# A change to a kernel

A Trainium2 kernel in raw Bass. Each change is traced through the code before it is run; then its result is given, and at the end why.

## The inputs

From the reference program:

~~~python
kernel_name = 'mk_decoder_postln_d1_seqx_r8_07e46f'
~~~

The reference program's inputs, by name, type and shape:

~~~text
x: float32 [4, 256, 256]
ctx_1024: float32 [4, 256, 128]
L0_attn_w_qkv: float32 [6144, 256]
L0_attn_w_o: float32 [256, 2048]
L0_xattn_Wq: float32 [128, 128]
L0_xattn_bq: float32 [128]
L0_xattn_Wk: float32 [128, 128]
L0_xattn_bk: float32 [128]
L0_ffn_weight: float32 [256, 256]
L0_ffn_gate_w: float32 [8, 256]
L0_ffn_A_w: float32 [8, 16, 256]
L0_ffn_B_w: float32 [8, 256, 16]
~~~

## The kernel

This version passes the check below. Parts that the changes do not touch are left out, as marked.

~~~python
from contextlib import ExitStack
import concourse.bass as bass
from concourse import mybir
F32 = mybir.dt.float32
F32R = mybir.dt.float32r
ALU = mybir.AluOpType
ACT = mybir.ActivationFunctionType
AX = mybir.AxisListType
P = 128
BATCH, SEQ, DM = 4, 256, 256
HEADS, HD, WINDOW = 16, 128, 64
CTX = 128
EXPERTS, RANK = 8, 16
LORA_ALPHA = 16.0
EPS = 1e-5
SCALE = float(HD) ** -0.5
TOK = BATCH * SEQ
KT = DM // P
TILES = TOK // P
GROUPS = HEADS // 2
SLOTS = 4
HALVES = BATCH // 2
PASS = GROUPS * 2 // SLOTS
UNITS = HALVES * PASS * SLOTS
LAST_IT = HALVES * PASS - 1
PAIR = 2 * SEQ
S0 = SEQ // 2
S1 = SEQ - WINDOW
SW = S0 + S1
FW = DM + EXPERTS + EXPERTS * RANK
PIECE = 512
QK_H0, QK_H1, WV, WO = range(4)
WARM_UP = 13
LOADED = 16
def build(nc, x_nat, x_T, ctx_T, w_qk, w_v, w_o, cross_wT, ffn_T, lora_bT,
          rope_cos, rope_sin, score_mask, identity, below, out):
    ctx = ExitStack()
    with ctx:
        def sb(name, shape, dt=F32):
            return ctx.enter_context(nc.sbuf_tensor(name, shape, dt))
        def bank(name):
            return ctx.enter_context(nc.psum_tensor(name, [P, 512], F32))
        def sem(name):
            return ctx.enter_context(nc.semaphore(name))
        x_hi = sb("x_hi", [P, KT, TOK], F32R)
        x_lo = sb("x_lo", [P, KT, TOK], F32R)
        acc = sb("acc", [P, TILES, DM])
        stage = sb("stage", [P, 4, PIECE])
        ff_sb = sb("ff_sb", [P, 2, 2, FW])
        lora = sb("lora", [P, 2, 2, PAIR // 2])
        qk_hi = sb("qk_hi", [P, 2, 2, KT, HD], F32R)
        qk_lo = sb("qk_lo", [P, 2, 2, KT, HD], F32R)
        v_hi = sb("v_hi", [P, KT, HEADS * HD], F32R)
        v_lo = sb("v_lo", [P, KT, HEADS * HD], F32R)
# ... lines 55 to 66 left out
        mix_T = sb("mix_T", [P, BATCH, 2, SEQ])
        cosT = sb("cosT", [P, PAIR])
        sinT = sb("sinT", [P, PAIR])
        mask = sb("mask", [P, SW])
        ident = sb("ident", [P, P])
        cross_w = sb("cross_w", [P, 2 * CTX + 2])
        xq_w, xk_w, xbias = cross_w[:, 0:CTX], cross_w[:, CTX:2 * CTX], cross_w[:, 2 * CTX:]
        ffn_w = sb("ffn_w", [P, KT, FW])
        lora_b = sb("lora_b", [P, DM])
        tri = sb("tri", [P, EXPERTS * EXPERTS])
        nmin = sb("nmin", [P, 2, 2])
        carrier = sb("carrier", [1, 2 * SLOTS])
        rsum = sb("rsum", [P, 2, 2])
        rinv = sb("rinv", [P, 2, 2])
        xmax = sb("xmax", [P, BATCH, 2])
        xsum = sb("xsum", [P, BATCH, 2])
        xinv = sb("xinv", [P, BATCH, 2])
        stats = sb("stats", [P, TILES, 6])
        moments = sb("moments", [P, 3, TILES, 2])
        veps = sb("veps", [P, 3, TILES])
        rstd = sb("rstd", [P, 3, TILES])
        power = sb("power", [P, 2])
        nlmax = sb("nlmax", [P, TILES])
        lexp = sb("lexp", [P, TILES, EXPERTS])
        before = sb("before", [P, TILES, EXPERTS, 2, EXPERTS])
        rank = sb("rank", [P, TILES * EXPERTS])
        chosen = sb("chosen", [P, TILES, EXPERTS])
        gsum = sb("gsum", [P, TILES])
        ginv = sb("ginv", [P, TILES])
        x_first = rope[:, 0:2, :]
        x_second = energy[:, 0:2, :, :].rearrange("p a b n -> p a (b n)")
        ctx_sb = kr[:, :, :].rearrange("p a n -> p (a n)")
        flat_vals = vals[:, :, :, :, :].rearrange("p a b c n -> p (a b c n)")
        xq_sb, xk_sb = flat_vals[:, 0:TOK], flat_vals[:, TOK:2 * TOK]
        def x1_T(part):
            i, n = part
            return energy[:, i // 2 % 2, :, i % 2 * P:(i % 2 + n) * P]
        def x2_T(part):
            i, n = part
            return energy[:, 2 + i // 2 % 2, :, i % 2 * P:(i % 2 + n) * P]
        def ff(part):
            i, n = part
            return ff_sb[:, i // 2 % 2, i % 2:i % 2 + n, :]
        def lora_t(part):
            i, n = part
            return lora[:, 0, i // 2 % 2, i % 2 * P:(i % 2 + n) * P].rearrange("p (m n) -> p m n", n=P)
        def lora_tT(part):
            i, n = part
            return lora[:, 1, i // 2 % 2, i % 2 * P:(i % 2 + n) * P]
        def rows(part):
            i, n = part
            return acc[:, i:i + n, :]
        def residual_in_bank(part):
            return part[0] >= 4
        def end(part):
            return part[0] + part[1]
# ... lines 123 to 127 left out
        last_banks_T = [bank_t[0], bank_t[1], bank_t[0], bank_t[1]]
        bank_y = dict(zip(range(4, TILES), last_banks))
        bank_x1T = {0: bank_t[1], 2: bank_t[1]} | dict(zip(range(4, TILES), last_banks_T))
        bank_xm = {0: bank_q, 2: bank_q} | bank_y
        bank_x2T = {0: bank_t[0], 2: bank_k} | dict(zip(range(4, TILES), last_banks_T))
        bank_ff = {0: bank_s, 2: [bank_q, bank_k]} | {i: [bank_x2T[i]] for i in range(4, TILES)}
        bank_lT = {0: bank_t[0], 2: bank_k} | dict(zip(range(4, TILES), last_banks_T))
        bank_f = {0: bank_q, 2: bank_q} | bank_y
        ctx_in = [sem(f"ctx_in{i}") for i in range(2)]
        xT_in, tab_in, ffn_in = (sem(n) for n in ("xT_in", "tab_in", "ffn_in"))
        piece_in = [sem(f"piece_in{i}") for i in range(4)]
        hi_done = [sem(f"hi_done{i}") for i in range(4)]
        lo_done = [sem(f"lo_done{i}") for i in range(4)]
        xhi_done, x_split = sem("xhi_done"), sem("x_split")
        xT2_in = sem("xT2_in")
        zeroed = sem("zeroed")
        xproj_ready, xproj_copied = sem("xproj_ready"), sem("xproj_copied")
        energy_ready, xmax_done, xexp_done, xinv_done, energy_done = (
            sem(n) for n in ("energy_ready", "xmax_done", "xexp_done", "xinv_done", "energy_done"))
        mix_ready, mix_copied = sem("mix_ready"), sem("mix_copied")
        q_ready, k_ready, v_ready, v_copied = (sem(n) for n in ("q_ready", "k_ready", "v_ready", "v_copied"))
        q_scaled, k_scaled, q_rotated, k_rotated = (
            sem(n) for n in ("q_scaled", "k_scaled", "q_rotated", "k_rotated"))
        scores_ready, masked_done, exp_done, rinv_done, probs_done = (
            sem(n) for n in ("scores_ready", "masked_done", "exp_done", "rinv_done", "probs_done"))
        t_ready, t_copied, o_ready = sem("t_ready"), sem("t_copied"), sem("o_ready")
        head_hi_done, head_done = sem("head_hi_done"), sem("head_done")
        last_y_ready = sem("last_y_ready")
        y_ready, y_added = sem("y_ready"), sem("y_added")
        ln_moments = [sem(f"ln_moments{i}") for i in range(3)]
        ln_stats, ln_veps = sem("ln_stats"), sem("ln_veps")
        ln_rstd = [sem(f"ln_rstd{i}") for i in range(3)]
        x1_done, x1T_ready, x1T_copied = sem("x1_done"), sem("x1T_ready"), sem("x1T_copied")
        xm_ready, x2_summed, x2_done, x2T_ready, x2T_copied = (
            sem(n) for n in ("xm_ready", "x2_summed", "x2_done", "x2T_ready", "x2T_copied"))
        ff_ready, ff_copied, base_done, lmax_done, lexp_done, gate_step, lora_done = (
            sem(n) for n in ("ff_ready", "ff_copied", "base_done", "lmax_done", "lexp_done", "gate_step",
                             "lora_done"))
        lT_ready, lT_copied, f_ready, x3_summed, x3_done = (
            sem(n) for n in ("lT_ready", "lT_copied", "f_ready", "x3_summed", "x3_done"))
        out_done = sem("out_done")
        loop_half = [0]
        def back(it, slot, n):
            turns, slot = divmod(slot - n, SLOTS)
            return (it + turns if turns else it), slot
        def present(it, slot, n):
            return not isinstance(it, int) or 0 <= SLOTS * it + slot - n < UNITS
        def first(it):
            return isinstance(it, int) and it == 0
        def half_of(it):
            return it // PASS if isinstance(it, int) else loop_half[0]
        def group_of(it, slot):
            return it * 2 + (slot // 2 - GROUPS * half_of(it))
        def wait(eng, semaphore, it, slot, each, plus):
            value = it * (each * SLOTS) + (each * slot + plus)
            if not isinstance(value, int) or value > 0:
                eng.wait_ge(semaphore, value)
        def wait_piece(eng, semaphore, it, slot, each=1):
            eng.wait_ge(semaphore, it * (2 * each) + each * (slot // 2 + 1))
        def all_steps(eng, step):
            for slot in range(SLOTS):
                step(0, slot)
            loop_half[0] = 0
            with eng.Fori(1, PASS) as it:
                for slot in range(SLOTS):
                    step(it, slot)
            for slot in range(SLOTS):
                step(PASS, slot)
            loop_half[0] = 1
            with eng.Fori(PASS + 1, 2 * PASS - 1) as it:
                for slot in range(SLOTS):
                    step(it, slot)
            for slot in range(SLOTS):
                step(LAST_IT, slot)
        B0, B1 = (0, 2), (2, 2)
        T4, T5, T6, T7 = ((i, 1) for i in range(4, TILES))
        def first_of_second_half(it, slot):
            return isinstance(it, int) and it == PASS and slot == 0
        def last(it, slot, n):
            return isinstance(it, int) and it == LAST_IT and slot == n
        def staged(piece):
            if piece == WV:
                return stage[:, piece, :].rearrange("p (k n) -> p k n", k=KT)
            return stage[:, piece, :]
        def weight_part(piece, it, slot, part):
            if piece == WV:
                return (v_hi, v_lo)[part][:, :, bass.ds(group_of(it, slot) * (2 * HD), 2 * HD)]
            if piece == WO:
                return (o_hi, o_lo)[part][:, bass.ds(group_of(it, slot) * (2 * DM), 2 * DM)]
            return (qk_hi, qk_lo)[part][:, piece, :, :, :].rearrange("p a k n -> p (a k n)")
        block = ctx.enter_context(nc.Block())
        @block.sync
        def _(sp):
            def load(piece, n, g):
                src = (w_qk[g, :, 0:PIECE], w_qk[g, :, PIECE:2 * PIECE], w_v[g, :, :], w_o[g, :, :])[piece]
                if not isinstance(n, int) or n:
                    sp.wait_ge(lo_done[piece], n)
                sp.dma_start(stage[:, piece, :], src).then_inc(piece_in[piece], 16)
            sp.dma_start(ctx_sb[:, 0:PAIR], ctx_T[:, 0:PAIR]).then_inc(ctx_in[0], 16)
            sp.dma_start(cross_w[:, :], cross_wT).then_inc(ctx_in[0], 16)
            sp.dma_start(ctx_sb[:, PAIR:2 * PAIR], ctx_T[:, PAIR:2 * PAIR]).then_inc(ctx_in[1], 16)
            sp.dma_start(x_first, x_T[:, :, 0:PAIR]).then_inc(xT_in, 16)
            load(QK_H0, 0, 0)
            sp.dma_start(cosT[:, :], rope_cos).then_inc(tab_in, 16)
            sp.dma_start(sinT[:, :], rope_sin).then_inc(tab_in, 16)
            load(QK_H1, 0, 0)
            load(WV, 0, 0)
            sp.dma_start(mask[:, :], score_mask).then_inc(tab_in, 16)
            sp.dma_start(ident[:, :], identity).then_inc(tab_in, 16)
            load(WO, 0, 0)
            sp.dma_start(acc[:, :, :], x_nat).then_inc(y_added, LOADED)
            sp.dma_start(ffn_w[:, :, :], ffn_T).then_inc(ffn_in, 16)
            sp.dma_start(lora_b[:, :], lora_bT).then_inc(ffn_in, 16)
            sp.dma_start(tri[:, :], below).then_inc(ffn_in, 16)
            load(QK_H0, 1, 1)
            load(QK_H1, 1, 1)
            load(WV, 1, 1)
            sp.wait_ge(mix_ready, BATCH)
            sp.dma_start(x_second, x_T[:, :, PAIR:2 * PAIR]).then_inc(xT2_in, 16)
            load(QK_H0, 2, 2)
            load(WO, 1, 1)
            with sp.Fori(2, GROUPS - 1) as n:
                load(QK_H1, n, n)
                load(WV, n, n)
                load(QK_H0, n + 1, n + 1)
                load(WO, n, n)
            load(QK_H1, GROUPS - 1, GROUPS - 1)
            load(WV, GROUPS - 1, GROUPS - 1)
            load(QK_H0, GROUPS, 0)
            load(WO, GROUPS - 1, GROUPS - 1)
            with sp.Fori(0, GROUPS - 1) as g:
                load(QK_H1, g + GROUPS, g)
                load(QK_H0, g + (GROUPS + 1), g + 1)
            load(QK_H1, 2 * GROUPS - 1, GROUPS - 1)
            for part in (B0, B1, T4, T5, T6, T7):
                sp.wait_ge(x3_done, end(part))
                sp.dma_start(out[:, part[0]:end(part), :], rows(part)).then_inc(out_done, 16)
            sp.wait_ge(out_done, 16 * 6)
        @block.tensor
        def _(pe):
            def three_passes(dst, w, x, first, last):
                for n, (a, b) in enumerate(((0, 0), (0, 1), (1, 0))):
                    mm = pe.matmul(dst, w[a], x[b], start=first and n == 0, stop=last and n == 2)
                return mm
            def project(dst, what, it, slot):
                pair, j = half_of(it), slot % 2
                for k in range(KT):
                    mm = three_passes(dst[:, :], (qk_hi[:, j, what, k, :], qk_lo[:, j, what, k, :]),
                                      (x_hi[:, k, pair * PAIR:(pair + 1) * PAIR],
                                       x_lo[:, k, pair * PAIR:(pair + 1) * PAIR]), k == 0, k == KT - 1)
                return mm
            def q_project(it, slot):
                wait_piece(pe, lo_done[slot % 2], it, slot)
                wait(pe, q_scaled, it, slot, 1, 0)
                project(bank_q, 0, it, slot).then_inc(q_ready, 1)
            def k_project(it, slot):
                wait(pe, k_scaled, it, slot, 1, 0)
                project(bank_k, 1, it, slot).then_inc(k_ready, 1)
            def v_project(it, slot):
                if half_of(it) == 0:
                    wait_piece(pe, lo_done[WV], it, slot)
                if first(it):
                    wait(pe, v_copied, it, slot, 1, 0)
                else:
                    wait(pe, y_added, it, slot, 1, LOADED - 3)
                for m in range(2):
# ... lines 294 to 300 left out
            def scores(it, slot):
                wait(pe, q_rotated, it, slot, 1, 1)
                wait(pe, k_rotated, it, slot, 1, 1)
                q, k = qr[:, slot % 2, :], kr[:, slot % 2, :]
                for b in range(2):
                    wait(pe, masked_done, it, slot, 2, b - 1)
                    o = b * SEQ
                    pe.matmul(bank_s[b][:, 0:S0], q[:, o:o + P], k[:, o:o + P], start=True, stop=True)
                    pe.matmul(bank_s[b][:, S0:SW], q[:, o + P:o + SEQ], k[:, o + WINDOW:o + SEQ],
                              start=True, stop=True).then_inc(scores_ready, 1)
            def transposes(it, slot):
                for b in range(2):
                    wait(pe, probs_done, it, slot, 2, b + 1)
                    wait(pe, t_copied, it, slot, 2, b - 1)
                    t, p = bank_t[b], probs[:, b, :]
                    pe.transpose(t[:, 0:P], p[:, 0:P], ident[:, :])
                    pe.transpose(t[:, P:P + WINDOW], p[0:WINDOW, P:2 * P], ident[0:WINDOW, 0:WINDOW])
                    pe.transpose(t[:, P + WINDOW:SW], p[:, 2 * P:3 * P], ident[:, :]).then_inc(t_ready, 1)
# ... lines 319 to 330 left out
            def add_residual(part, bank, stop):
                return pe.matmul(bank[:, 0:DM], ident[:, :], acc[:, part[0], :], start=False, stop=stop)
            def last_out_project(part):
                i = part[0]
                pe.wait_ge(head_done, UNITS)
                c = (i - 4) * P
                for j in range(2):
                    o = ((GROUPS - 1) * 2 + j) * DM
                    mm = three_passes(bank_y[i][:, 0:DM],
                                      (head_hi[:, 2 + j, c:c + P], head_lo[:, 2 + j, c:c + P]),
                                      [w[:, o:o + DM] for w in (o_hi, o_lo)], j == 0, False)
                pe.wait_ge(y_added, LOADED + UNITS - 5 + i // 2)
                add_residual(part, bank_y[i], True).then_inc(last_y_ready, 1)
            def out_project(it, slot):
                pair, b = divmod(slot, 2)
# ... lines 346 to 348 left out
                if present(it, slot, -3):
                    wait(pe, v_copied, *back(it, slot, -3), 1, 1)
                else:
                    wait(pe, y_added, it, slot, 1, LOADED)
                for m in range(2):
# ... lines 354 to 360 left out
            def step(it, slot):
                if last(it, slot, 2):
                    pe.wait_ge(x2_summed, end(B0))
                if first_of_second_half(it, slot):
                    pe.wait_ge(x_split, 2)
                q_project(it, slot)
                k_project(it, slot)
                if last(it, slot, 1):
                    x1_transposes(B0)
                if last(it, slot, 3):
                    x1_transposes(B1)
                    lora_transposes(B0)
                if last(it, slot, 2):
                    x2_transposes(B0)
                if first(it) and slot == 0:
                    cross_energy()
# ... lines 377 to 380 left out
                if last(it, slot, 2):
                    pe.wait_ge(masked_done, 2 * (UNITS - 3))
                    feed_forward(B0)
                if last(it, slot, 1):
                    pe.wait_ge(x1T_copied, end(B0))
                if last(it, slot, 3):
                    pe.wait_ge(x1T_copied, end(B1))
                    pe.wait_ge(lT_copied, end(B0))
                if present(it, slot, 2):
                    transposes(*back(it, slot, 2))
                if first(it) and slot == 1:
                    pe.wait_ge(mix_copied, BATCH)
                if last(it, slot, 1):
                    pe.wait_ge(q_scaled, UNITS - 2)
                    cross_mix(B0)
                if last(it, slot, 2):
                    pe.wait_ge(ff_copied, end(B0))
                if last(it, slot, 3):
                    pe.wait_ge(q_scaled, UNITS)
                    lora_add(B0)
                if present(it, slot, 1):
                    scores(*back(it, slot, 1))
# ... lines 403 to 406 left out
            def cross_project():
                for n in range(4):
                    pe.wait_ge(ctx_in[n // 2], (32, 16)[n // 2])
                    w, o = (xq_w, xk_w)[n % 2], (n // 2) * PAIR
                    pe.matmul(proj_bank[n][:, :], w[:, :], ctx_sb[:, o:o + PAIR],
                              start=True, stop=True).then_inc(xproj_ready, 1)
            def cross_energy():
                pe.wait_ge(xproj_copied, 4)
                for b in range(BATCH):
                    for m in range(2):
                        o = b * SEQ
                        mm = pe.matmul(proj_bank[b][:, m * SEQ:(m + 1) * SEQ],
                                       xq_sb[:, o + m * P:o + (m + 1) * P], xk_sb[:, o:o + SEQ],
                                       start=True, stop=True)
                    mm.then_inc(energy_ready, 1)
            def cross_transposes():
                pe.wait_ge(tab_in, 64)
                for b in range(BATCH):
                    pe.wait_ge(energy_done, b + 1)
                    for k in range(2):
                        for m in range(2):
                            c = k * SEQ + m * P
                            mm = pe.transpose(proj_bank[b][:, c:c + P], energy[:, b, m, k * P:(k + 1) * P],
                                              ident[:, :])
                    mm.then_inc(mix_ready, 1)
            def transpose_part(part, dst):
                i, n = part
                for k in range(KT):
                    for m in range(n):
                        c = (k * n + m) * P
                        mm = pe.transpose(dst[:, c:c + P], acc[:, i + m, k * P:(k + 1) * P], ident[:, :])
                return mm
            def x1_transposes(part):
                pe.wait_ge(x1_done, end(part))
                transpose_part(part, bank_x1T[part[0]]).then_inc(x1T_ready, part[1])
            def cross_mix(part):
# ... lines 443 to 452 left out
            def x2_transposes(part):
                pe.wait_ge(x2_done, end(part))
                transpose_part(part, bank_x2T[part[0]]).then_inc(x2T_ready, part[1])
# ... lines 456 to 465 left out
            def last_gates(part):
                pe.wait_ge(x2T_copied, end(part))
                for k in range(KT):
                    mm = pe.matmul(bank_x2T[part[0]][:, DM:FW], x2_T(part)[:, k, :], ffn_w[:, k, DM:FW],
                                   start=(k == 0), stop=(k == KT - 1))
                mm.then_inc(ff_ready, 1)
            def last_dense(part):
                for k in range(KT):
                    pe.matmul(bank_f[part[0]][:, 0:DM], x2_T(part)[:, k, :], ffn_w[:, k, 0:DM],
                              start=(k == 0), stop=False)
                add_residual(part, bank_f[part[0]], False)
            def lora_transposes(part):
                i, n = part
                pe.wait_ge(lora_done, end(part))
                for m in range(n):
                    mm = pe.transpose(bank_lT[i][:, m * P:(m + 1) * P], lora_t(part)[:, m, :], ident[:, :])
                mm.then_inc(lT_ready, n)
            def lora_add(part):
                i, n = part
                pe.wait_ge(lT_copied, end(part))
                for m in range(n):
                    mm = pe.matmul(bank_f[i][:, m * DM:(m + 1) * DM], lora_tT(part)[:, m * P:(m + 1) * P],
                                   lora_b[:, :], start=not residual_in_bank(part), stop=True)
                mm.then_inc(f_ready, n)
# ... lines 490 to 497 left out
            transposes(LAST_IT, 2)
            pe.wait_ge(x3_summed, end(B0))
            cross_mix(B1)
            v_project(LAST_IT, 3)
# ... lines 502 to 529 left out
            last_gates(T5)
            pe.wait_ge(ff_copied, end(T4))
            x2_transposes(T6)
            last_dense(T5)
            pe.wait_ge(ff_copied, end(T5))
            x2_transposes(T7)
            last_gates(T6)
            last_dense(T6)
            pe.wait_ge(ff_copied, end(T6))
            lora_transposes(T4)
            last_gates(T7)
            lora_add(T4)
            last_dense(T7)
            pe.wait_ge(ff_copied, end(T7))
            lora_transposes(T5)
            lora_add(T5)
# ... lines 546 to 550 left out
        def _(dve):
            def q_scale(it, slot):
                rotate(it, slot, q_ready, q_rotated, bank_q, 0).then_inc(q_scaled, 1)
            def k_scale(it, slot):
                rotate(it, slot, k_ready, k_rotated, bank_k, 2).then_inc(k_scaled, 1)
            def rotate(it, slot, ready, rotated, src, n):
                wait(dve, ready, it, slot, 1, 1)
                wait(dve, rotated, it, slot, 1, 0)
                h = HD // 2
                dve.tensor_tensor(rope[:, n, :], src[:, :], cosT[:, :], ALU.mult)
                dve.tensor_tensor(rope[0:h, n + 1, :], src[h:HD, :], sinT[h:HD, :], ALU.mult)
                return dve.tensor_tensor(rope[h:HD, n + 1, :], src[0:h, :], sinT[0:h, :], ALU.mult)
            def mask_and_max(it, slot):
                for b in range(2):
                    wait(dve, scores_ready, it, slot, 2, b + 1)
                    wait(dve, exp_done, it, slot, 2, b - 1)
                    dve.memset(carrier[0:1, 2 * slot + b:2 * slot + b + 1], 0.0)
                    for t, (a, z) in enumerate(((0, S0), (S0, SW))):
                        last = dve.tensor_tensor_reduce(masked[:, b, a:z], bank_s[b][:, a:z], mask[:, a:z],
                                                        -SCALE, 3e38, ALU.add, ALU.min, nmin[:, b, t:t + 1])
                    last.then_inc(masked_done, 1)
            def normalise(it, slot):
                for b in range(2):
                    wait(dve, exp_done, it, slot, 2, b + 1)
                    dve.reciprocal(rinv[:, b, :], rsum[:, b, :]).then_inc(rinv_done, 1)
                    wait(dve, rinv_done, it, slot, 2, b + 1)
                    dve.tensor_scalar(probs[:, b, 0:S0], probs[:, b, 0:S0], rinv[:, b, 0:1], None, ALU.mult)
                    dve.tensor_scalar(probs[:, b, P + WINDOW:], probs[:, b, P + WINDOW:], rinv[:, b, 1:2],
                                      None, ALU.mult).then_inc(probs_done, 1)
            def head_low(it, slot):
                wait(dve, head_hi_done, it, slot, 1, 1)
                dve.tensor_tensor(head_lo[:, slot, :], bank_o[:, :], head_hi[:, slot, :].bitcast(F32),
                                  ALU.subtract).then_inc(head_done, 1)
            def add_output(it, slot):
                wait(dve, y_ready, it, slot, 1, 1)
                wait(dve, y_added, it, slot, 1, LOADED)
                sums = rows((4 * half_of(it) + 2 * (slot % 2), 2)).rearrange("p m n -> p (m n)")
                dve.tensor_tensor(sums, bank_vy[:, :], sums, ALU.add).then_inc(y_added, 1)
            def cross_max(b):
                dve.wait_ge(energy_ready, b + 1)
                dve.tensor_reduce(xmax[:, b, :], proj_bank[b][:, :].rearrange("p (m n) -> p m n", m=2),
                                  AX.X, ALU.max, negate=True).then_inc(xmax_done, 1)
            def cross_normalise(b):
                dve.wait_ge(xexp_done, b + 1)
                dve.reciprocal(xinv[:, b, :], xsum[:, b, :]).then_inc(xinv_done, 1)
                dve.wait_ge(xinv_done, b + 1)
                for m in range(2):
                    last = dve.tensor_scalar(energy[:, b, m, :], energy[:, b, m, :], xinv[:, b, m:m + 1],
                                             None, ALU.mult)
                last.then_inc(energy_done, 1)
            def split_x_first():
                dve.wait_ge(xT_in, 16)
                dve.tensor_copy(x_hi[:, :, 0:PAIR], x_first).then_inc(xhi_done, 1)
                dve.wait_ge(xhi_done, 1)
                dve.tensor_tensor(x_lo[:, :, 0:PAIR], x_first, x_hi[:, :, 0:PAIR].bitcast(F32),
                                  ALU.subtract).then_inc(x_split, 1)
            def step(it, slot):
# ... lines 608 to 616 left out
                if last(it, slot, 0):
                    norm_sums(0, B0)
                    norm_sums(0, B1)
                if last(it, slot, 1):
                    ln2_sums(B0)
                if last(it, slot, 2):
                    gating(B0)
                if last(it, slot, 3):
                    ln3_sums(B0)
                if present(it, slot, 1):
                    normalise(*back(it, slot, 1))
                if last(it, slot, 0):
                    norm_apply(0, B0, x1_done)
                if last(it, slot, 1):
                    norm_apply(1, B0, x2_done)
                if present(it, slot, 4):
                    add_output(*back(it, slot, 4))
                if present(it, slot, 2):
                    head_low(*back(it, slot, 2))
                if last(it, slot, 1):
                    norm_apply(0, B1, x1_done)
                if last(it, slot, 3):
                    norm_apply(2, B0, x3_done)
            counted = 0
            def summed(part, m):
                return bank_y[m][:, 0:DM] if residual_in_bank(part) else acc[:, m, :]
            def norm_sums(norm, part):
                nonlocal counted
                i, n = part
                for m in range(i, i + n):
                    dve.bn_stats(stats[:, m, :], summed(part, m)).then_inc(ln_stats, 1)
                counted += n
                dve.wait_ge(ln_stats, counted)
                for m in range(i, i + n):
                    last = dve.bn_aggr(moments[:, norm, m, :], stats[:, m, :])
                last.then_inc(ln_moments[norm], n)
            def norm_apply(norm, part, done):
                dve.wait_ge(ln_rstd[norm], end(part))
                for m in range(part[0], end(part)):
                    dve.tensor_scalar(acc[:, m, :], summed(part, m), moments[:, norm, m, 0:1],
                                      rstd[:, norm, m:m + 1], ALU.subtract, ALU.mult).then_inc(done, 1)
            def last_sums(norm, part, ready, value):
                dve.wait_ge(ready, value)
                norm_sums(norm, part)
            def ln2_sums(part):
                i, n = part
                dve.wait_ge(x1_done, end(part))
                dve.wait_ge(xm_ready, end(part))
                dve.tensor_tensor(rows(part), bank_xm[i][:, 0:n * DM].rearrange("p (m n) -> p m n", m=n),
                                  rows(part), ALU.add).then_inc(x2_summed, n)
                dve.wait_ge(x2_summed, end(part))
                norm_sums(1, part)
            gates = 0
            def counted_gate(instruction):
                nonlocal gates
                gates += 1
                instruction.then_inc(gate_step, 1)
                return gates
            def gating(part):
                (i, n), e8, z = part, EXPERTS, end(part)
                f = ff(part)
                logit = f[:, :, DM:DM + e8]
                dve.wait_ge(ff_copied, z)
                dve.tensor_reduce(nlmax[:, i:z], logit, AX.X, ALU.max, negate=True).then_inc(lmax_done, n)
                for t in range(i, z):
                    other = logit[:, t - i, :].unsqueeze(1).to_broadcast([P, e8, e8])
                    mine = logit[:, t - i, :].unsqueeze(2).to_broadcast([P, e8, e8])
                    larger, equal = before[:, t, :, 0, :], before[:, t, :, 1, :]
                    compared = counted_gate(dve.tensor_tensor(equal, other, mine, ALU.is_equal))
                    dve.tensor_tensor(larger, other, mine, ALU.is_gt)
                    dve.wait_ge(gate_step, compared)
                    made = counted_gate(dve.tensor_tensor(
                        equal, equal, tri[:, :].rearrange("p (e f) -> p e f", f=e8), ALU.mult))
                dve.wait_ge(gate_step, made)
                made = counted_gate(dve.tensor_reduce(
                    rank[:, i * e8:z * e8], before[:, i:z, :, :, :].rearrange("p m e t f -> p (m e) (t f)"),
                    AX.X, ALU.add))
                dve.wait_ge(lexp_done, z)
                dve.wait_ge(gate_step, made)
                for t in range(i, z):
                    made = counted_gate(dve.scalar_tensor_tensor(
                        chosen[:, t, :], rank[:, t * e8:(t + 1) * e8], 1.5, lexp[:, t, :], ALU.is_lt, ALU.mult,
                        accum_out=gsum[:, t:t + 1]))
                dve.wait_ge(gate_step, made)
                made = counted_gate(dve.reciprocal(ginv[:, i:z], gsum[:, i:z]))
                dve.wait_ge(gate_step, made)
                for t in range(i, z):
                    dve.scalar_tensor_tensor(lora_t(part)[:, t - i, :].rearrange("p (e r) -> p e r", e=e8),
                                             f[:, t - i, DM + e8:FW].rearrange("p (e r) -> p e r", e=e8),
                                             ginv[:, t:t + 1],
                                             chosen[:, t, :].unsqueeze(2).to_broadcast([P, e8, RANK]),
                                             ALU.mult, ALU.mult).then_inc(lora_done, 1)
            def ln3_sums(part):
                i, n = part
                dve.wait_ge(base_done, end(part))
                dve.wait_ge(f_ready, end(part))
                dve.tensor_tensor(rows(part), bank_f[i][:, 0:n * DM].rearrange("p (m n) -> p m n", m=n),
                                  rows(part), ALU.add).then_inc(x3_summed, n)
                dve.wait_ge(x3_summed, end(part))
                norm_sums(2, part)
            for b in range(2):
                dve.memset(probs[:, b, P:P + WINDOW], 0.0).then_inc(zeroed, 1)
            dve.memset(power[:, :], -0.5).then_inc(zeroed, 1)
            split_x_first()
            dve.wait_ge(x_split, 1)
            dve.wait_ge(tab_in, 64)
            all_steps(dve, step)
            mask_and_max(LAST_IT, 3)
            normalise(LAST_IT, 3)
            ln2_sums(B1)
            head_low(LAST_IT, 2)
            norm_apply(1, B1, x2_done)
            add_output(LAST_IT, 0)
            head_low(LAST_IT, 3)
            add_output(LAST_IT, 1)
            last_sums(0, T4, last_y_ready, 1)
            last_sums(0, T5, last_y_ready, 2)
            norm_apply(0, T4, x1_done)
            last_sums(0, T6, last_y_ready, 3)
            norm_apply(0, T5, x1_done)
            last_sums(0, T7, last_y_ready, 4)
            norm_apply(0, T6, x1_done)
            norm_apply(0, T7, x1_done)
            last_sums(1, T4, xm_ready, end(T4))
            gating(B1)
            norm_apply(1, T4, x2_done)
            last_sums(1, T5, xm_ready, end(T5))
            last_sums(1, T6, xm_ready, end(T6))
            norm_apply(1, T5, x2_done)
            last_sums(1, T7, xm_ready, end(T7))
            norm_apply(1, T6, x2_done)
            norm_apply(1, T7, x2_done)
            gating(T4)
            ln3_sums(B1)
            gating(T5)
            norm_apply(2, B1, x3_done)
            last_sums(2, T4, f_ready, end(T4))
            gating(T6)
            norm_apply(2, T4, x3_done)
            last_sums(2, T5, f_ready, end(T5))
            gating(T7)
            norm_apply(2, T5, x3_done)
            last_sums(2, T6, f_ready, end(T6))
            last_sums(2, T7, f_ready, end(T7))
            norm_apply(2, T6, x3_done)
            norm_apply(2, T7, x3_done)
        @block.scalar
        def _(act):
            def weight_high(piece, it, slot):
                wait_piece(act, piece_in[piece], it, slot, 16)
                if piece in (QK_H0, QK_H1):
                    wait(act, k_ready, it, slot, 1, -1)
                act.activation(weight_part(piece, it, slot, 0), staged(piece), ACT.Copy).then_inc(hi_done[piece], 1)
            def copy_probs(it, slot):
                for b in range(2):
                    wait(act, t_ready, it, slot, 2, b + 1)
                    wait(act, o_ready, it, slot, 2, b - 1)
                    act.activation(probs_T[:, b, :], bank_t[b][:, 0:SW], ACT.Copy).then_inc(t_copied, 1)
            def head_high(it, slot):
                wait(act, o_ready, it, slot, 2, 2)
                if not first(it):
                    wait(act, y_added, it, 2 * (slot // 2), 1, LOADED - 2)
                act.activation(head_hi[:, slot, :], bank_o[:, :], ACT.Copy).then_inc(head_hi_done, 1)
            def exps(it, slot):
                for b in range(2):
                    wait(act, masked_done, it, slot, 2, b + 1)
                    wait(act, t_ready, it, slot, 2, b - 1)
                    act.activation(probs[:, b, 0:S0], masked[:, b, 0:S0], ACT.Exp, bias=nmin[:, b, 0:1],
                                   scale=-1.0, accum_out=rsum[:, b, 0:1])
                    act.activation(probs[:, b, P + WINDOW:], masked[:, b, S0:SW], ACT.Exp, bias=nmin[:, b, 1:2],
                                   scale=-1.0, accum_out=rsum[:, b, 1:2]).then_inc(exp_done, 1)
            def copy_values(it, slot):
                pair, b = divmod(slot, 2)
                wait(act, v_ready, it, slot, 1, 1)
                wait(act, o_ready, it, 2 * pair, 2, -4)
                act.activation(vals[:, pair, b, :, :].rearrange("p m n -> p (m n)"), bank_vy[:, :],
                               ACT.Copy).then_inc(v_copied, 1)
            def step(it, slot):
# ... lines 795 to 799 left out
                if last(it, slot, 1):
                    copy_x1T(B0)
                if last(it, slot, 3):
                    copy_x1T(B1)
                    copy_loraT(B0)
                if last(it, slot, 2):
                    copy_x2T(B0)
                if first(it) and slot == 2:
                    act.wait_ge(xT2_in, 16)
# ... lines 809 to 815 left out
                if last(it, slot, 2):
                    copy_ff(B0)
                if present(it, slot, 2):
                    copy_probs(*back(it, slot, 2))
                if present(it, slot, 1):
                    exps(*back(it, slot, 1))
                if last(it, slot, 2):
                    gate_exps(B0)
                if present(it, slot, 2):
                    head_high(*back(it, slot, 2))
            def cross_exps():
                for b in range(BATCH):
                    act.wait_ge(xmax_done, b + 1)
                    for m in range(2):
                        last = act.activation(energy[:, b, m, :], proj_bank[b][:, m * SEQ:(m + 1) * SEQ], ACT.Exp,
                                              bias=xmax[:, b, m:m + 1], accum_out=xsum[:, b, m:m + 1])
                    last.then_inc(xexp_done, 1)
            def copy_mix():
                for b in range(BATCH):
                    act.wait_ge(mix_ready, b + 1)
                    act.activation(mix_T[:, b, :, :].rearrange("p k n -> p (k n)"), proj_bank[b][:, :],
                                   ACT.Copy).then_inc(mix_copied, 1)
            def add_bias(n):
                act.wait_ge(xproj_ready, n + 1)
                act.wait_ge(ctx_in[0], 32)
                dst, o = (xq_sb, xk_sb)[n % 2], (n // 2) * PAIR
                act.activation(dst[:, o:o + PAIR], proj_bank[n][:, :], ACT.Identity,
                               bias=xbias[:, n % 2:n % 2 + 1]).then_inc(xproj_copied, 1)
            def copy_T(src, dst, part, copied):
                n = part[1] * P
                act.activation(dst, src[:, 0:KT * n].rearrange("p (k n) -> p k n", k=KT),
                               ACT.Copy).then_inc(copied, part[1])
            def copy_x1T(part):
                act.wait_ge(x1T_ready, end(part))
                copy_T(bank_x1T[part[0]], x1_T(part), part, x1T_copied)
            def copy_x2T(part):
                act.wait_ge(x2T_ready, end(part))
                copy_T(bank_x2T[part[0]], x2_T(part), part, x2T_copied)
            def copy_ff(part):
                o = DM if residual_in_bank(part) else 0
                for m in range(part[1]):
                    act.wait_ge(ff_ready, part[0] + m + 1)
                    act.activation(ff(part)[:, m, o:FW], bank_ff[part[0]][m][:, o:FW],
                                   ACT.Copy).then_inc(ff_copied, 1)
            def gate_exps(part):
                act.wait_ge(lmax_done, end(part))
                for m in range(part[1]):
                    i = part[0] + m
                    act.activation(lexp[:, i, :], ff(part)[:, m, DM:DM + EXPERTS], ACT.Exp,
                                   bias=nlmax[:, i:i + 1]).then_inc(lexp_done, 1)
            def copy_loraT(part):
                act.wait_ge(lT_ready, end(part))
                act.activation(lora_tT(part), bank_lT[part[0]][:, 0:part[1] * P],
                               ACT.Copy, scale=LORA_ALPHA).then_inc(lT_copied, part[1])
            add_bias(0)
            weight_high(QK_H0, 0, 0)
            for n in (1, 2, 3):
                add_bias(n)
            act.wait_ge(zeroed, 3)
            all_steps(act, step)
            copy_probs(LAST_IT, 2)
            exps(LAST_IT, 3)
            copy_values(LAST_IT, 3)
            head_high(LAST_IT, 2)
            copy_probs(LAST_IT, 3)
            head_high(LAST_IT, 3)
            copy_x2T(B1)
            copy_x1T(T4)
            copy_x1T(T5)
            copy_ff(B1)
            copy_x1T(T6)
            copy_x1T(T7)
            gate_exps(B1)
            copy_loraT(B1)
            copy_x2T(T4)
            copy_x2T(T5)
            copy_ff(T4)
            copy_ff(T5)
            copy_x2T(T6)
            gate_exps(T4)
            copy_x2T(T7)
            copy_ff(T6)
            copy_loraT(T4)
            gate_exps(T5)
            copy_ff(T7)
            copy_loraT(T5)
            gate_exps(T6)
            copy_loraT(T6)
            gate_exps(T7)
            copy_loraT(T7)
        @block.gpsimd
        def _(pool):
            def weight_low(piece, it, slot):
                wait_piece(pool, hi_done[piece], it, slot)
                pool.tensor_tensor(weight_part(piece, it, slot, 1), staged(piece),
                                   weight_part(piece, it, slot, 0).bitcast(F32),
                                   ALU.subtract).then_inc(lo_done[piece], 1)
            def rotate(it, slot, scaled, n, dst, rotated):
                wait(pool, scaled, it, slot, 1, 1)
                wait(pool, scores_ready, it, slot, 2, -2)
                pool.tensor_tensor(dst[:, slot % 2, :], rope[:, n, :], rope[:, n + 1, :],
                                   ALU.add).then_inc(rotated, 1)
            def step(it, slot):
                if present(it, slot, -1):
                    ahead = back(it, slot, -1)
                    weight_low(ahead[1] % 2, *ahead)
                if half_of(it) == 0:
                    weight_low((WV, WO)[slot % 2], it, slot)
                rotate(it, slot, q_scaled, 0, qr, q_rotated)
                rotate(it, slot, k_scaled, 2, kr, k_rotated)
                if first(it) and slot == 2:
                    pool.wait_ge(xhi_done, 2)
                    pool.tensor_tensor(x_lo[:, :, PAIR:2 * PAIR], x_second,
                                       x_hi[:, :, PAIR:2 * PAIR].bitcast(F32), ALU.subtract).then_inc(x_split, 1)
                if last(it, slot, 0):
                    inverse_std(0, B0)
                    inverse_std(0, B1)
                if last(it, slot, 1):
                    inverse_std(1, B0)
                if last(it, slot, 2):
                    add_dense(B0)
                if last(it, slot, 3):
                    inverse_std(2, B0)
            count = 0
            def inverse_std(norm, part):
                nonlocal count
                i, z = part[0], end(part)
                pool.wait_ge(ln_moments[norm], z)
                pool.tensor_scalar(veps[:, norm, i:z], moments[:, norm, i:z, 1], EPS, None,
                                   ALU.add).then_inc(ln_veps, 1)
                count += 1
                pool.wait_ge(ln_veps, count)
                pool.tensor_tensor(rstd[:, norm, i:z], veps[:, norm, i:z], power[:, 0:z - i],
                                   ALU.pow).then_inc(ln_rstd[norm], z - i)
            def add_dense(part):
                pool.wait_ge(ff_copied, end(part))
                pool.tensor_tensor(rows(part), rows(part), ff(part)[:, :, 0:DM],
                                   ALU.add).then_inc(base_done, part[1])
            pool.wait_ge(zeroed, 3)
            weight_low(QK_H0, 0, 0)
            all_steps(pool, step)
            inverse_std(1, B1)
            for part in (T4, T5, T6, T7):
                inverse_std(0, part)
            inverse_std(1, T4)
            add_dense(B1)
            for part in (T5, T6, T7):
                inverse_std(1, part)
            inverse_std(2, B1)
            for part in (T4, T5, T6, T7):
                inverse_std(2, part)
def kernel(**inputs):
    import numpy as np
    import concourse.bacc as bacc
    from concourse.bass_utils import run_bass_kernel_spmd
    f32 = np.float32
    a = {k: np.asarray(v) for k, v in inputs.items()}
    x = a["x"].reshape(TOK, DM)
    wqkv, inner = a["L0_attn_w_qkv"], HEADS * HD
    qk = wqkv[:2 * inner].reshape(2, GROUPS, 2, HD, KT, P)
    v = wqkv[2 * inner:].reshape(GROUPS, 2 * HD, KT, P)
    o = a["L0_attn_w_o"].reshape(DM, GROUPS, 2, HD)
    lay = {
        "x_nat": x.reshape(TILES, P, DM).transpose(1, 0, 2),
        "x_T": x.reshape(TOK, KT, P).transpose(2, 1, 0),
        "ctx_T": a["ctx_1024"].reshape(TOK, CTX).T,
        "w_qk": qk.transpose(1, 5, 2, 0, 4, 3).reshape(GROUPS, P, 2 * PIECE),
        "w_v": v.transpose(0, 3, 2, 1).reshape(GROUPS, P, PIECE),
        "w_o": o.transpose(1, 3, 2, 0).reshape(GROUPS, P, PIECE),
        "cross_wT": np.concatenate([a["L0_xattn_Wq"].T, a["L0_xattn_Wk"].T,
                                    np.stack([a["L0_xattn_bq"], a["L0_xattn_bk"]], axis=1)], axis=1),
        "ffn_T": np.concatenate([a["L0_ffn_weight"], a["L0_ffn_gate_w"],
                                 a["L0_ffn_A_w"].reshape(EXPERTS * RANK, DM)], axis=0)
                   .reshape(FW, KT, P).transpose(2, 1, 0),
        "lora_bT": a["L0_ffn_B_w"].transpose(0, 2, 1).reshape(EXPERTS * RANK, DM),
    }
    half = HD // 2
    inv_freq = (f32(1.0) / f32(10000.0) ** (np.arange(0, HD, 2, dtype=f32) / f32(HD))).astype(f32)
    angle = inv_freq[:, None] * np.arange(SEQ, dtype=f32)[None, :]
    cos, sin = np.cos(angle).astype(f32), np.sin(angle).astype(f32)
    query = np.arange(P)[:, None]
    key0, key1 = np.arange(S0)[None, :], np.arange(WINDOW, SEQ)[None, :]
    seen = np.concatenate([(key0 <= query) & (key0 > query - WINDOW),
                           (key1 <= query + P) & (key1 > query + P - WINDOW)], axis=1)
    expert = np.arange(EXPERTS)
    lay |= {
        "rope_cos": np.tile(np.concatenate([cos, cos]), (1, 2)),
        "rope_sin": np.tile(np.concatenate([sin, -sin]), (1, 2)),
        "score_mask": np.where(seen, f32(0), f32(-1e30)),
        "identity": np.eye(P, dtype=f32),
        "below": np.tile((expert[None, :] < expert[:, None]).astype(f32).reshape(1, -1), (P, 1)),
    }
    nc = bacc.Bacc("TRN2", target_bir_lowering=False, num_devices=1)
    arrays, args = {}, []
    for name, value in lay.items():
        arrays[name + "_dram"] = np.ascontiguousarray(value)
        args.append(nc.dram_tensor(name + "_dram", value.shape, F32, kind="ExternalInput").ap())
    args.append(nc.dram_tensor("out_dram", (P, TILES, DM), F32, kind="ExternalOutput").ap())
    build(nc, *args)
    r = run_bass_kernel_spmd(nc, [arrays], core_ids=[0])
    got = r.results[0]["out_dram"]
    return np.ascontiguousarray(got.transpose(1, 0, 2)).reshape(BATCH, SEQ, DM)
~~~

## The check

Each version is built for the chip and then run in the instruction-level simulator with its race detector on. The run must end, and the outputs must be finite and agree with the reference within bounds. A version can fail by a data race, a semaphore race, a deadlock, NaN or inf, wrong values, a read of memory that it has not written, or a refusal by the build. The simulator fills memory that was never written with NaN and refuses most reads of bytes that still belong to an earlier tile.

## Change 1, to the kernel above

~~~diff
--- before.py
+++ after.py
@@ -30,7 +30,7 @@
 FW = DM + EXPERTS + EXPERTS * RANK
 PIECE = 512
 QK_H0, QK_H1, WV, WO = range(4)
-WARM_UP = 13
+WARM_UP = 15
 LOADED = 16
 def build(nc, x_nat, x_T, ctx_T, w_qk, w_v, w_o, cross_wT, ffn_T, lora_bT,
           rope_cos, rope_sin, score_mask, identity, below, out):
@@ -85,6 +85,7 @@
         moments = sb("moments", [P, 3, TILES, 2])
         veps = sb("veps", [P, 3, TILES])
         rstd = sb("rstd", [P, 3, TILES])
+        nshift = sb("nshift", [P, 3, TILES])
         power = sb("power", [P, 2])
         nlmax = sb("nlmax", [P, TILES])
         lexp = sb("lexp", [P, TILES, EXPERTS])
@@ -160,6 +161,7 @@
         x1_done, x1T_ready, x1T_copied = sem("x1_done"), sem("x1T_ready"), sem("x1T_copied")
         xm_ready, x2_summed, x2_done, x2T_ready, x2T_copied = (
             sem(n) for n in ("xm_ready", "x2_summed", "x2_done", "x2T_ready", "x2T_copied"))
+        shift_done = sem("shift_done")
         ff_ready, ff_copied, base_done, lmax_done, lexp_done, gate_step, lora_done = (
             sem(n) for n in ("ff_ready", "ff_copied", "base_done", "lmax_done", "lexp_done", "gate_step",
                              "lora_done"))
@@ -749,16 +751,12 @@
             gating(T4)
             ln3_sums(B1)
             gating(T5)
-            norm_apply(2, B1, x3_done)
             last_sums(2, T4, f_ready, end(T4))
             gating(T6)
-            norm_apply(2, T4, x3_done)
             last_sums(2, T5, f_ready, end(T5))
             gating(T7)
-            norm_apply(2, T5, x3_done)
             last_sums(2, T6, f_ready, end(T6))
             last_sums(2, T7, f_ready, end(T7))
-            norm_apply(2, T6, x3_done)
             norm_apply(2, T7, x3_done)
         @block.scalar
         def _(act):
@@ -841,6 +839,15 @@
                 dst, o = (xq_sb, xk_sb)[n % 2], (n // 2) * PAIR
                 act.activation(dst[:, o:o + PAIR], proj_bank[n][:, :], ACT.Identity,
                                bias=xbias[:, n % 2:n % 2 + 1]).then_inc(xproj_copied, 1)
+            shifts = 0
+            def norm_apply(norm, part, done):
+                nonlocal shifts
+                shifts += part[1]
+                act.wait_ge(shift_done, shifts)
+                for m in range(part[0], end(part)):
+                    src = bank_y[m][:, 0:DM] if residual_in_bank(part) else acc[:, m, :]
+                    act.activation(acc[:, m, :], src, ACT.Identity, bias=nshift[:, norm, m:m + 1],
+                                   scale=rstd[:, norm, m:m + 1]).then_inc(done, 1)
             def copy_T(src, dst, part, copied):
                 n = part[1] * P
                 act.activation(dst, src[:, 0:KT * n].rearrange("p (k n) -> p k n", k=KT),
@@ -884,8 +891,8 @@
             copy_x1T(T5)
             copy_ff(B1)
             copy_x1T(T6)
+            gate_exps(B1)
             copy_x1T(T7)
-            gate_exps(B1)
             copy_loraT(B1)
             copy_x2T(T4)
             copy_x2T(T5)
@@ -900,9 +907,13 @@
             copy_ff(T7)
             copy_loraT(T5)
             gate_exps(T6)
+            norm_apply(2, B1, x3_done)
             copy_loraT(T6)
             gate_exps(T7)
+            norm_apply(2, T4, x3_done)
             copy_loraT(T7)
+            norm_apply(2, T5, x3_done)
+            norm_apply(2, T6, x3_done)
         @block.gpsimd
         def _(pool):
             def weight_low(piece, it, slot):
@@ -947,6 +958,11 @@
                 pool.wait_ge(ln_veps, count)
                 pool.tensor_tensor(rstd[:, norm, i:z], veps[:, norm, i:z], power[:, 0:z - i],
                                    ALU.pow).then_inc(ln_rstd[norm], z - i)
+            def shift(norm, part):
+                pool.wait_ge(ln_rstd[norm], end(part))
+                for m in range(part[0], end(part)):
+                    pool.tensor_scalar(nshift[:, norm, m:m + 1], moments[:, norm, m, 0:1], rstd[:, norm, m:m + 1],
+                                       -1.0, ALU.mult, ALU.mult).then_inc(shift_done, 1)
             def add_dense(part):
                 pool.wait_ge(ff_copied, end(part))
                 pool.tensor_tensor(rows(part), rows(part), ff(part)[:, :, 0:DM],
@@ -955,15 +971,22 @@
             weight_low(QK_H0, 0, 0)
             all_steps(pool, step)
             inverse_std(1, B1)
+            inverse_std(0, T4)
+            inverse_std(0, T5)
+            inverse_std(0, T6)
+            inverse_std(0, T7)
+            add_dense(B1)
             for part in (T4, T5, T6, T7):
-                inverse_std(0, part)
-            inverse_std(1, T4)
-            add_dense(B1)
-            for part in (T5, T6, T7):
                 inverse_std(1, part)
             inverse_std(2, B1)
-            for part in (T4, T5, T6, T7):
-                inverse_std(2, part)
+            shift(2, B1)
+            inverse_std(2, T4)
+            shift(2, T4)
+            inverse_std(2, T5)
+            shift(2, T5)
+            inverse_std(2, T6)
+            shift(2, T6)
+            inverse_std(2, T7)
 def kernel(**inputs):
     import numpy as np
     import concourse.bacc as bacc
~~~

### Trace

1. Hunks, in order.
 - `WARM_UP` 13 -> 15. Its use is not in the printed lines.
 - New SBUF tile `nshift` [P, 3, TILES], F32, 96 bytes per partition.
 - New semaphore `shift_done`.
 - Vector tail: four `norm_apply(2, ...)` calls removed (B1, T4, T5, T6). The T7 call stays.
 - Scalar: new `norm_apply` reading `acc` or `bank_y[m]`, `nshift`, `rstd`; writing `acc`; incrementing `done` (`x3_done`).
 - Scalar tail: `gate_exps(B1)` moves ahead of `copy_x1T(T7)`.
 - Scalar tail: `norm_apply(2, ...)` inserted for B1, T4, T5, T6.
 - Pool: new `shift`, writing `nshift` and incrementing `shift_done`.
 - Pool tail: `add_dense(B1)` moves ahead of `inverse_std(1, T4)`; `shift` calls follow `inverse_std(2, ...)` for B1, T4, T5, T6.

2. `WARM_UP`. The constant's use lies in left-out lines, presumably a count of tensor instructions before the real work. The printed lines do not let this be settled, and nothing rests on it below.

3. `nshift` and its arithmetic. Normalising is (x - mean) * rstd. The shift writes `moments[..., 0:1]` * rstd * -1.0 = -mean * rstd. The activation computes func(scale * in + bias) with scale = rstd and bias = nshift, so the result is x * rstd - mean * rstd. Values agree apart from rounding.
 Operands: Pool reads and writes SBUF only; its pointer scalar `rstd[:, norm, m:m + 1]` is [P, 1], and -1.0 is an immediate. The activation's scale and bias are [P, 1] operands, which the Trainium skill's ScalarE page allows. The PSUM source is legal for ScalarE and the output is SBUF.

4. Who writes `nshift` before ACT reads it? `shift(2, B1)` increments twice (m = 2, 3), T4, T5, T6 once each: totals 2, 3, 4, 5. ACT's `shifts` runs 2, 3, 4, 5 for B1, T4, T5, T6. Only Pool increments `shift_done`, so each wait names its own shift. Inside Pool, `pool.wait_ge(ln_rstd[norm], end(part))` stands before the read of `rstd`; `moments` was waited for by `inverse_std` through `ln_moments`. ACT's read of `rstd` is behind `shift_done`, issued after that same wait. All reads have their writer first.

5. Does ACT's write of `acc` clash with the vector engine? For B1, `ln3_sums(B1)` writes rows(B1), waits `x3_summed`, runs `bn_stats`, waits `ln_stats`, then `bn_aggr` increments `ln_moments[2]`. Pool waits on that, then shifts, then ACT runs. For T4 the summed source is `bank_y[4]`; `bn_stats` has finished reading it by the same chain, and PE's last write precedes `f_ready`. `last_dense` reads `acc[:, 4, :]` through `add_residual` on PE before `lora_add(T4)`, whose `f_ready` the vector engine awaits. The list `last_banks` is left out, so whether four tiles use distinct banks cannot be read; the chain above covers each tile's own accesses.

6. `gate_exps(B1)` moved: a cycle? It waits `lmax_done` >= 4, from `gating(B1)`, which needs `ff_copied` >= 4 (`copy_ff(B1)` is earlier on ACT) and stands after `last_sums(1, T4, xm_ready, 5)`. That needs `cross_mix(T4)`, whose place on PE is left out. It needs T4's x1 copied, and `copy_x1T(T4)` is earlier. Only a PE wait for T7's copy before `cross_mix(T4)` would close a cycle; no printed line has one. `norm_apply(0, T7)` on the vector engine does not wait on that copy.

7. `add_dense(B1)` moved ahead of `inverse_std(1, T4)`: it waits `ff_copied` >= 4. That comes from `copy_ff(B1)`, needing `x2_done` for B1, which needs `inverse_std(1, B1)`, first on the Pool tail. No dependency on `inverse_std(1, T4)` appears. The `ln_veps` count is a build-time counter in Pool order: consistent.

8. Do ACT's new waits stall the gating chain? `norm_apply(2, B1)` follows `gate_exps(T6)`; it needs `ln3_sums(B1)`, before `gating(T6)` on the vector engine: met. `norm_apply(2, T4)` follows `gate_exps(T7)`; `last_sums(2, T4)` precedes `gating(T6)`: met. `norm_apply(2, T5)` comes after `copy_loraT(T7)`; `last_sums(2, T5)` precedes `gating(T7)`: met. `norm_apply(2, T6)` needs `f_ready` >= 7, from `copy_loraT(T6)`, already issued. Pool's `inverse_std(1, T7)` precedes `inverse_std(2, B1)` and needs `last_sums(1, T7)`, earlier than `ln3_sums(B1)`. No cycle in the printed tails.

9. Who increments `x3_done` now, and in what order? SP does `sp.wait_ge(x3_done, end(part))` with 2, 4, 5, 6, 7, 8 and then DMAs `rows(part)`. Increments: B0 by the vector engine (+2), B1, T4, T5, T6 by ACT (+2, +1, +1, +1), T7 by the vector engine (+1). Before the change every increment came from one in-order queue. Is the vector engine's T7 increment ordered after ACT's T6 increment?
 T7's waits: `dve.wait_ge(ln_rstd[norm], end(part))`, i.e. `ln_rstd[2]` >= 8. That comes from Pool's `inverse_std(2, T7)`, which follows `shift(2, T6)` on Pool. Pool never waits for ACT's normalisation; the shift only releases ACT. `last_sums(2, T7, f_ready, 8)` waits for PE's `lora_add(T7)`, which waits `lT_copied` >= 8 from `copy_loraT(T7)`.

10. On ACT, `copy_loraT(T7)` stands after `norm_apply(2, T4)` but before `norm_apply(2, T5)` and `norm_apply(2, T6)`. So T7's increment is ordered after those of B1 and T4, and after neither T5's nor T6's.
 A run by hand: `x3_done` stands at 6 after T5; ACT is delayed on T6; Pool finishes `inverse_std(2, T7)`; the vector engine's T7 `norm_apply` raises it to 7. SP's wait for 7 passes and sends `rows(T6)` from `acc[:, 6, :]` while ACT is still to write it. Likewise, with T5 delayed, a wait for 6 can be met by T7. The waits for 6 and 7 can thus be met by different increments. The skill's overview has engines ordered only by semaphores, and no semaphore goes from ACT's T5 or T6 to the vector engine.

11. Does likely timing excuse it? T7 takes two further Pool instructions after T6's shift, so T6 may well finish first in the simulated timing, and values may come out right. The ordering is still absent, which is what the race detector judges. The wait for 8 is sound, since it needs all increments. B0's increments precede B1's: `norm_apply(2, B0)` is earlier on the vector queue than `ln3_sums(B1)`, which ACT's B1 step depends on.

12. Weighing. Arithmetic, operand legality, shift counts and the printed wait chains hold. The one fault is `x3_done` having two unordered producers near the end, T5/T6 on ACT against T7 on the vector engine. It would appear as a semaphore race on SP's waits for 6 and 7, with the unprotected DMA read of `acc` as the data-side consequence. Forecast: the race detector refuses the version with a semaphore race.

Verdict before the run: it fails with a semaphore race (chance of passing: 8 in 100).

### Result

The version failed with a semaphore race.

~~~text
SemaphoreRace: DVE (I-3154) increments semaphore 179:x3_done from 7 to 8 and is not ordered after SP (I-155)'s wait for it >= 6, which can be met by Activation (I-3903) (incremented it to 6) and also by this update: on hardware the wait may pass after either.
~~~

## Trying a fix

Step 10 found this fault: DVE I-3154 is T7's update (7 to 8), and SP I-155's wait >= 6 is T5's, met by ACT I-3903. T7 needs its own semaphore; having DVE wait for ACT would also order it, but would serialise the split work.

~~~diff
--- before.py
+++ after.py
@@ -162,5 +162,5 @@
         xm_ready, x2_summed, x2_done, x2T_ready, x2T_copied = (
             sem(n) for n in ("xm_ready", "x2_summed", "x2_done", "x2T_ready", "x2T_copied"))
-        shift_done = sem("shift_done")
+        shift_done, x3_last = sem("shift_done"), sem("x3_last")
         ff_ready, ff_copied, base_done, lmax_done, lexp_done, gate_step, lora_done = (
             sem(n) for n in ("ff_ready", "ff_copied", "base_done", "lmax_done", "lexp_done", "gate_step",
@@ -263,5 +263,8 @@
             load(QK_H1, 2 * GROUPS - 1, GROUPS - 1)
             for part in (B0, B1, T4, T5, T6, T7):
-                sp.wait_ge(x3_done, end(part))
+                if part == T7:
+                    sp.wait_ge(x3_last, 1)
+                else:
+                    sp.wait_ge(x3_done, end(part))
                 sp.dma_start(out[:, part[0]:end(part), :], rows(part)).then_inc(out_done, 16)
             sp.wait_ge(out_done, 16 * 6)
@@ -758,5 +761,5 @@
             last_sums(2, T6, f_ready, end(T6))
             last_sums(2, T7, f_ready, end(T7))
-            norm_apply(2, T7, x3_done)
+            norm_apply(2, T7, x3_last)
         @block.scalar
         def _(act):
~~~

The counter `x3_done` now ends at 7: two from the vector engine for B0, ordered before ACT's five through B1's moments and shift. Waits for 2, 4, 5, 6 and 7 therefore name their own producers, and `x3_last` has one increment and one wait. The patch adds one semaphore. A second fault hidden behind this report, in left-out lines or an `acc` access, is possible but unlikely, since T7's update is the last of the chain. Chance of passing: 93 in 100.

The patched version passed the check.

The pass confirms that the patch cures the fault: `x3_last` carries the Vector engine's T7 increment alone, and every wait on `x3_done` then names its part. It was not run on a chip. The patch adds no order and gives up only one more semaphore; the change is kept whole. Giving ACT's five increments a semaphore of their own, with lower counts, would serve too. No hunk was tested alone.

## Why change 1 failed

The deciding rule, which the message applies, is that a wait may not be satisfiable by an update ordered neither after it nor after the increments it counted. Before the change every increment came from Vector, in order.

A chip could be harmed too: the Trainium skill says engines synchronise only through semaphores, so a wait met early could let the DMA store stale rows. That order was not run.

The trace in hindsight. The forecast was right, by the right cause; steps 9 and 10 decided it and hold. The message confirms one of the two loose waits, and its count shows that T6 came first in the simulated order, as step 11 expected. Step 2 (`WARM_UP`), step 5 (`last_banks`) and step 6 (the place of `cross_mix(T4)`) rested on left-out lines. The patched version keeps those changes and passed, so none of them stops the check. Step 9 also leans on `lora_add(T7)`, whose call is not printed.

To carry over. When part of a completion count moves to another engine, check for every intermediate wait whether an increment that it does not count, from either engine, can arrive before one that it does count; if nothing orders the two, and nothing orders the uncounted one after the wait, the shared count no longer says which part is done.
